# A change to a kernel

A Trainium2 kernel in Tile. Each change is traced through the code before it is run; then its result is given, and at the end why.

## The inputs

The reference program's inputs, by name, type and shape:

~~~text
x: float32 [16, 256, 320]
ctx_2048: float32 [16, 256, 512]
fside_S_0: float32 [256]
L0_xattn_Wq: float32 [320, 320]
L0_xattn_Wk: float32 [512, 320]
L0_xattn_Wv: float32 [512, 320]
L0_xattn_Wk_ip: float32 [512, 320]
L0_xattn_Wv_ip: float32 [512, 320]
L0_xattn_Wout: float32 [320, 320]
L0_xattn_bout: float32 [320]
L1_xattn_W_q: float32 [320, 320]
L1_xattn_W_k: float32 [512, 320]
L1_xattn_W_v: float32 [512, 320]
L1_xattn_W_k_ip: float32 [512, 320]
L1_xattn_W_v_ip: float32 [512, 320]
L1_xattn_W_out: float32 [320, 320]
L1_xattn_b_out: float32 [320]
~~~

## The kernel

This version passes the check below. Lines that stand in the diff are not repeated here, as marked.

~~~python
from contextlib import ExitStack
import concourse.bass as bass
import concourse.tile as tile
from concourse import mybir
from concourse.masks import make_identity
from concourse._compat import with_exitstack
F32 = mybir.dt.float32
FR = mybir.dt.float32r
AF = mybir.ActivationFunctionType
ALU = mybir.AluOpType
AX = mybir.AxisListType
PSUM = bass.MemoryType.PSUM
DRAM = bass.MemoryType.DRAM
B = 16
S = 256
H = 20
HP = 24
D = 16
CP = 384
E = 512
T0 = 77
NIP = 4
T1 = S - NIP
DUP = S // 2 - NIP
SCALE = 0.25
EPS2 = 1e-24
NG = H // 4
KS0 = 127
KS1 = 100
XROW = 48
@with_exitstack
def xattn2(
    ctx: ExitStack,
    tc: tile.TileContext,
    xT_d: bass.AP,
    cT_d: bass.AP,
    cip_d: bass.AP,
    cipT_d: bass.AP,
    mk_d: bass.AP,
    wq0_d: bass.AP,
    wk0_d: bass.AP,
    wki0_d: bass.AP,
    wv0_d: bass.AP,
    wvi0_d: bass.AP,
    wo0_d: bass.AP,
    bo0_d: bass.AP,
    wq1_d: bass.AP,
    wk1_d: bass.AP,
    wki1_d: bass.AP,
    wv1_d: bass.AP,
    wvi1_d: bass.AP,
    wo1_d: bass.AP,
    bo1_d: bass.AP,
    ind0_d: bass.AP,
    ind1_d: bass.AP,
    tmask_d: bass.AP,
    bmask_d: bass.AP,
    out_d: bass.AP,
):
    nc = tc.nc
    f = lambda ap: ap.bitcast(F32)
    mm = nc.tensor.matmul
    def dma(out, in_):
        nc.sync.dma_start(*(f(ap) if ap.dtype == FR else ap for ap in (out, in_)))
    def after(late, early):
        tc.add_manual_dep(
            late.ins,
            early.ins.name,
            mybir.DependencyInfo(mybir.DependencyClass.NoSync, mybir.DependencyReason.DATA),
            reason="order in a bank",
        )
# ... lines 72 to 79 stand in the diff
    nc.scalar.copy(ident_r, ident)
    mk = const.tile([128, 8], F32, tag="mk", name="mk")
    dma(mk, mk_d)
    bo = const.tile([128, 2, 3], F32, tag="bo", name="bo")
    dma(bo[:, 0, :], bo0_d)
    dma(bo[:, 1, :], bo1_d)
    tmask = const.tile([128, 3], F32, tag="tmask", name="tmask")
    dma(tmask, tmask_d)
    bmask = const.tile([128, CP], F32, tag="bmask", name="bmask")
    dma(bmask, bmask_d)
    vip = const.tile([64, CP], F32, tag="vip", name="vip")
    kd = [dram.tile([B, 3, CP, S], F32, name=f"kd{l}") for l in range(2)]
    vd = dram.tile([B, 128, 5 * H * 32], F32, name="vd")
    gd = dram.tile([B, 128, 7 * 128], F32, name="gd")
    md = dram.tile([B, 2, 79, S], F32, name="md")
    def load_w(pool, w_d, n, tag, keep=None):
        rows = w_d.shape[0]
        kt = rows // 128
        raw = pool.tile([128, 4, CP], F32, tag="wraw", name="wraw", bufs=2)[:, :kt, :n]
        dma(raw, w_d.rearrange("(k p) n -> p k n", p=128))
        hl = (keep or pool).tile([128, 2, kt, n], FR, tag=tag, name=tag, bufs=1)
        nc.scalar.copy(hl[:, 0], raw)
        nc.vector.tensor_sub(hl[:, 1], raw, f(hl[:, 0]))
        return hl
    def prod(out, lhs, rhs, kt, lsel, rsel):
        terms = [(k, a, b) for k in range(kt) for a, b in ((0, 0), (0, 1), (1, 0))]
        first = last = None
        for i, (k, a, b) in enumerate(terms):
            last = mm(out, lsel(lhs, a, k), rsel(rhs, b, k), start=i == 0, stop=i == len(terms) - 1)
            first = first or last
        return first, last
    with tc.tile_pool(name="p1", bufs=2) as p1:
        wk0 = load_w(p1, wk0_d, CP, "wk0")
        wki0 = load_w(p1, wki0_d, CP, "wki0")
        wk1 = load_w(p1, wk1_d, CP, "wk1")
        wv0 = load_w(p1, wv0_d, 320, "wv0")
        wvi0 = load_w(p1, wvi0_d, 320, "wvi0")
        wv1 = load_w(p1, wv1_d, 320, "wv1")
        cipT = p1.tile([128, 4, 64], F32, tag="cipT", name="cipT", bufs=1)
        dma(cipT, cipT_d.rearrange("(k p) n -> p k n", p=128))
        cip = p1.tile([128, 2, 4, 64], FR, tag="cip", name="cip", bufs=1)
        nc.scalar.copy(cip[:, 0], cipT)
        nc.vector.tensor_sub(cip[:, 1], cipT, f(cip[:, 0]))
        kip = p1.tile([128, 2, 3, 64], FR, tag="kip", name="kip", bufs=1)
        wki1 = load_w(p1, wki1_d, CP, "wtmp")
        kp = bank("G")
        prev = None
        for m in range(3):
            o = kp[:, m * 64 : (m + 1) * 64]
            a, z = prod(o, wki1, cip, 4, lambda t, s, k: t[:, s, k, m * 128 : (m + 1) * 128], lambda t, s, k: t[:, s, k, :])
            if prev is not None:
                after(a, prev)
            prev = z
        kpv = kp[:, :192].rearrange("p (m n) -> p m n", n=64)
        nc.scalar.copy(kip[:, 0], kpv)
        nc.vector.tensor_sub(kip[:, 1], kpv, f(kip[:, 0]))
        wvi1 = load_w(p1, wvi1_d, CP, "wtmp")
        vp = bank("G")
        prod(vp[:64, :CP], cip, wvi1, 4, lambda t, s, k: t[:, s, k, :], lambda t, s, k: t[:, s, k, :])
        nc.vector.tensor_copy(vip, vp[:64, :CP])
        cipn = p1.tile([64, E], F32, tag="cipn", name="cipn", bufs=1)
        dma(cipn, cip_d)
        sq = p1.tile([64, E], F32, tag="sq", name="sq", bufs=1)
        nc.vector.tensor_mul(sq, cipn, cipn)
        nrm = p1.tile([64, 1], F32, tag="nrm", name="nrm", bufs=1)
        nc.vector.tensor_reduce(nrm, sq, axis=AX.X, op=ALU.add)
        nc.scalar.activation(nrm, nrm, AF.Sqrt)
        nc.vector.tensor_scalar_max(nrm, nrm, 1e-12)
        nc.vector.reciprocal(nrm, nrm)
        dg = p1.tile([64, 64], F32, tag="dg", name="dg", bufs=1)
        nc.vector.tensor_scalar_mul(dg, ident[:64, :64], nrm)
        ones = p1.tile([64, 128], F32, tag="ones", name="ones", bufs=1)
        nc.vector.memset(ones, 1.0)
        rp = bank("G")
        mm(rp[:, :64], ones, dg, start=True, stop=True)
        rn = p1.tile([128, 64], F32, tag="rn", name="rn", bufs=1)
        nc.vector.tensor_copy(rn, rp[:, :64])
        vst = [p1.tile([128, 5, H, 32], F32, tag=f"vst{i}", name=f"vst{i}", bufs=1) for i in range(2)]
        gst = [p1.tile([128, 7, 128], FR, tag=f"gst{i}", name=f"gst{i}", bufs=1) for i in range(2)]
        mst = [p1.tile([79, 2, S], FR, tag=f"mst{i}", name=f"mst{i}", bufs=1) for i in range(2)]
        ind0 = p1.tile([2, S], F32, tag="ind0", name="ind0", bufs=1)
        dma(ind0, ind0_d)
        ind0r = p1.tile([2, S], FR, tag="ind0r", name="ind0r", bufs=1)
        nc.scalar.copy(ind0r, ind0)
        for i in range(2):
            nc.gpsimd.memset(vst[i], 0.0)
            for t, c in ((0, 0), (1, 1), (4, 2)):
                nc.vector.tensor_scalar_add(vst[i][:, t, :, 16], vst[i][:, t, :, 16], tmask[:, c : c + 1])
            for t in (2, 3):
                nc.vector.memset(vst[i][:, t, :, 16], 1.0)
            nc.gpsimd.memset(f(gst[i]), 0.0)
            nc.gpsimd.memset(f(mst[i]), 0.0)
            dma(mst[i][77:79, 0, :], ind0r)
        for c in range(B // 2):
            craw = p1.tile([128, 4, 2 * S], F32, tag="craw", name="craw", bufs=1)
            dma(
                craw, cT_d[:, 2 * c * S : 2 * (c + 1) * S].rearrange("(k p) n -> p k n", p=128)
            )
            ct = p1.tile([128, 2, 4, 2, S], FR, tag="ct", name="ct")
            flat = ct.rearrange("p s k b t -> p s k (b t)")
            nc.scalar.copy(flat[:, 0], craw)
            nc.vector.tensor_sub(flat[:, 1], craw, f(flat[:, 0]))
            for l in range(2):
                kst = [p1.tile([128, 3, 2, S], FR, tag=f"kst{s}", name=f"kst{s}") for s in range(2)]
                for m in range(3):
                    ms = slice(m * 128, (m + 1) * 128)
                    parts = ((wk0, 0, 78, 0), (wki0, 76, S, 1)) if l == 0 else ((wk1, 0, T1, 0),)
                    for w, lo, hi, skip in parts:
                        n = hi - lo
                        kp = bank("ST"[m % 2])[:, : 2 * n]
                        prod(kp, w, ct, 4, lambda t, s, k: t[:, s, k, ms], lambda t, s, k: t[:, s, k, :, lo:hi])
                        ov = kp.rearrange("p (b t) -> p b t", b=2)[:, :, skip:]
                        o = slice(lo + skip, hi)
                        nc.scalar.copy(kst[0][:, m, :, o], ov)
                        nc.vector.tensor_sub(kst[1][:, m, :, o], ov, f(kst[0][:, m, :, o]))
                if l == 1:
                    for s in range(2):
                        nc.gpsimd.tensor_copy(
                            kst[s][:, :, :, T1:],
                            f(kip[:, s, :, 8 * c : 8 * (c + 1)]).rearrange("p m (b n) -> p m b n", b=2),
                        )
                for b in range(2):
                    for r, s in ((0, 0), (1, 0), (2, 1)):
                        dma(
                            kd[l][2 * c + b, r].rearrange("(m p) t -> p m t", p=128), kst[s][:, :, b, :]
                        )
            for b in range(2):
                bb = 2 * c + b
                V, G, M = vst[b], gst[b], mst[b]
                for t, w, lo, sc in (
                    (0, wv0, 0, tmask[:, 0:1]),
                    (1, wvi0, 0, tmask[:, 1:2]),
                    (2, wvi0, 128, 1.0),
# ... lines 213 to 219 stand in the diff
                    nc.scalar.activation(
                        V[:, t, :, 0:16], vp[:, :320].rearrange("p (h d) -> p h d", d=D), AF.Copy, scale=sc
                    )
                gp = []
                for lo in (0, DUP):
                    g = bank("P")
                    prod(
                        g[:, :S], ct, ct, 4, lambda x, s, k: x[:, s, k, b, lo : lo + 128], lambda x, s, k: x[:, s, k, b, :]
                    )
                    gp.append(g)
                ga, gb = gp
                rnb = rn[:, 4 * bb : 4 * bb + 4].unsqueeze(1).to_broadcast([128, H, NIP])
                nc.vector.tensor_mul(
                    V[:, 3, :, 17:21], ga[:, T1:S].unsqueeze(1).to_broadcast([128, H, NIP]), rnb
                )
                nc.vector.scalar_tensor_tensor(
                    V[:, 4, :, 17:21],
                    gb[:, T1:S].unsqueeze(1).to_broadcast([128, H, NIP]),
                    tmask[:, 2:3],
                    rnb,
                    op0=ALU.mult,
                    op1=ALU.mult,
                )
                dma(vd[bb].rearrange("p (t h e) -> p t h e", t=5, h=H), V)
                nc.scalar.activation(M[:T0, 0, T0:], ga[:T0, T0:S], AF.Copy, scale=0.5)
                nc.vector.scalar_tensor_tensor(
                    M[:T0, 1, T0:], ga[:T0, T0:S], 0.5, f(M[:T0, 0, T0:]), op0=ALU.mult, op1=ALU.subtract
                )
                dma(md[bb].rearrange("s p t -> p s t"), M)
                nc.scalar.copy(G[:, 0, :], ga[:, 0:128])
                nc.scalar.copy(G[:, 1, 4:], ga[:, 128:T1])
                nc.scalar.activation(G[:, 2, :], gb[:, 0:128], AF.Copy, scale=tmask[:, 2:3])
                nc.scalar.activation(G[:, 3, 4:], gb[:, 128:T1], AF.Copy, scale=tmask[:, 2:3])
                nc.vector.tensor_sub(G[:, 4, :], ga[:, 0:128], f(G[:, 0, :]))
                nc.vector.scalar_tensor_tensor(
                    G[:, 5, :], gb[:, 0:128], tmask[:, 2:3], f(G[:, 2, :]), op0=ALU.mult, op1=ALU.subtract
                )
                nc.vector.tensor_scalar_mul(G[:, 5, :], f(G[:, 5, :]), 2.0)
                nc.vector.scalar_tensor_tensor(
                    G[:, 6, 4:], gb[:, 128:T1], tmask[:, 2:3], f(G[:, 3, 4:]), op0=ALU.mult, op1=ALU.subtract
                )
                dma(gd[bb], G.rearrange("p g n -> p (g n)"))
    wp = ctx.enter_context(tc.tile_pool(name="wp", bufs=1))
    NR = 2
    qs = [[wp.tile([128, 4, S], FR, tag=f"qs{l}{i}", name=f"qs{l}{i}") for i in range(NR)] for l in range(2)]
    ks = [[wp.tile([128, 4, S], FR, tag=f"ks{l}{i}", name=f"ks{l}{i}") for i in range(NR)] for l in range(2)]
    kip = [wp.tile([48, 4, 32], F32, tag=f"kip{i}", name=f"kip{i}") for i in range(2)]
    with tc.tile_pool(name="p2", bufs=1) as p2:
        wq = [load_w(p2, w, CP, f"wq{l}", wp) for l, w in enumerate((wq0_d, wq1_d))]
        wo = [load_w(p2, w, CP, f"wo{l}", wp) for l, w in enumerate((wo0_d, wo1_d))]
        ind1 = p2.tile([4, 4, S], F32, tag="ind1", name="ind1")
        dma(ind1, ind1_d)
        ind1r = p2.tile([4, 4, S], FR, tag="ind1r", name="ind1r")
        nc.scalar.copy(ind1r, ind1)
        for i in range(NR):
            nc.gpsimd.memset(f(qs[1][i]), 0.0)
            nc.gpsimd.memset(f(ks[1][i]), 0.0)
            dma(ks[1][i][96:100], ind1r)
    zone = wp.tile([128, 32], F32, tag="zone", name="zone")
    nc.vector.memset(zone, 0.0)
    nc.vector.memset(zone[:, 21:22], 4.0)
    for i in range(2):
        nc.gpsimd.memset(kip[i], 0.0)
    pip = [wp.tile([128, 8, 32], F32, tag=f"pip{i}", name=f"pip{i}") for i in range(2)]
    hsn = [wp.tile([128, 3, 8, 2, 16], F32, tag=f"hsn{i}", name=f"hsn{i}") for i in range(2)]
    for i in range(2):
        nc.gpsimd.memset(pip[i], 0.0)
        nc.gpsimd.memset(hsn[i], 0.0)
    w2 = ctx.enter_context(tc.tile_pool(name="w2", bufs=2))
    def split(src, name, eng):
        hl = w2.tile([128, 2, 3, S], FR, tag="hl", name=name)
        nc.scalar.copy(hl[:, 0], src)
        eng.tensor_sub(hl[:, 1], src, f(hl[:, 0]))
        return hl
    def project(w, a, evac):
        for m in range(3):
# ... lines 296 to 324 stand in the diff
            prod(sf[:, : T0 + 1], qh, kt, 3, lambda x_, s, k: x_[:, s, k, t * 128 : (t + 1) * 128], lambda x_, s, k: x_[:, s, k, :])
            mx = w2.tile([128, 1], F32, tag="mx", name="mx")
            nc.vector.tensor_reduce(mx, sp, axis=AX.X, op=ALU.max)
            nc.vector.tensor_scalar_mul(mx, mx, -SCALE)
            tp = w2.tile([128, T0], F32, tag="tp", name="tp")
            zs = w2.tile([128, 1], F32, tag="zs", name="zs")
# ... lines 331 to 498 stand in the diff
        u = small(1, "u")
        nc.vector.tensor_mul(u, nt[:, :, :, 16], nt[:, :, :, 16])
        nc.vector.scalar_tensor_tensor(u, u, EPS2, nt[:, :, :, 21], op0=ALU.mult, op1=ALU.max)
        r = small(1, "r")
        nc.scalar.activation(r, u, AF.Ln)
        nc.scalar.activation(r, r, AF.Exp, scale=-0.5)
        w = small(1, "w")
        nc.vector.tensor_mul(w, r, r)
        nc.vector.tensor_mul(w, w, u)
        nc.vector.tensor_scalar(w, w, -0.5, 1.5, op0=ALU.mult, op1=ALU.add)
        nc.vector.tensor_mul(r, r, w)
        b4 = lambda t: t.unsqueeze(3).to_broadcast([128, NG, 8, NIP])
        a = small(NIP, "a")
        nc.vector.tensor_mul(a, nt[:, :, :, 17:21], b4(r))
        nc.vector.scalar_tensor_tensor(a, a, 2.0, nt[:, :, :, 22:26], op0=ALU.mult, op1=ALU.add)
        m4 = small(1, "m4")
        nc.vector.tensor_reduce(m4, a, axis=AX.X, op=ALU.max)
        nc.vector.tensor_sub(a, a, b4(m4))
        nc.scalar.activation(a, a, AF.Exp, scale=SCALE)
        z4 = small(1, "z4")
        nc.vector.tensor_reduce(z4, a, axis=AX.X, op=ALU.add)
        nc.vector.reciprocal(z4, z4)
        nc.vector.tensor_mul(z4, z4, mk.unsqueeze(1).to_broadcast([128, NG, 8]))
        pi = pip[b % 2]
# ... lines 523 to 529 stand in the diff
        nc.gpsimd.tensor_copy(sel, ident[:64, 4 * b : 4 * b + 4].unsqueeze(1).to_broadcast([64, 32, NIP]))
# ... lines 531 to 536 stand in the diff
                hn[:, :n, :, par],
                nt[:, par::2, :, 0:16],
                rz[:, par::2].unsqueeze(3).to_broadcast([128, n, 8, 16]),
            )
        def extra(hT):
            for p in range(3):
# ... lines 543 to 555 stand in the diff
    "wq1", "wk1", "wki1", "wv1", "wvi1", "wo1", "bo1",
    "ind0", "ind1", "tmask", "bmask",
]
def _layout(np, inputs):
    a = {k: np.asarray(v) for k, v in inputs.items()}
    x, c = a["x"], a["ctx_2048"]
    def cols_dh(w):
        w = w.reshape(w.shape[0], H, D).transpose(0, 2, 1)
        return np.pad(w, ((0, 0), (0, 0), (0, HP - H))).reshape(w.shape[0], CP)
    def rows(w):
        return np.pad(w, ((0, CP - w.shape[0]), (0, 0)))
    def by_slot(w):
        w = np.pad(w.reshape(NG, 4, D, -1), ((0, 1), (0, 0), (0, 0), (0, 0)))
        return w.reshape(3, 2, 4, D, -1).transpose(0, 2, 1, 3, 4).reshape(CP, -1)
    def bias(v):
        return np.pad(v, (0, CP - v.shape[0])).reshape(3, 128).T
    p = np.arange(128)
    t = np.arange(S)
    o = {
        "xT": np.pad(x.transpose(0, 2, 1), ((0, 0), (0, CP - 320), (0, 0))),
        "cT": c.transpose(2, 0, 1).reshape(E, B * S),
        "cip": c[:, T1:].reshape(B * NIP, E),
        "cipT": c[:, T1:].reshape(B * NIP, E).T,
        "mk": np.tile(a["fside_S_0"].reshape(8, 32).T, (4, 1)),
    }
    for l, n in enumerate(("L0_xattn_W", "L1_xattn_W_")):
        o[f"wq{l}"] = rows(cols_dh(a[n + "q"]))
        o[f"wk{l}"] = cols_dh(a[n + "k"])
        o[f"wv{l}"] = a[n + "v"]
        o[f"wki{l}"] = cols_dh(a[n + "k_ip"])
        o[f"wvi{l}"] = a[n + "v_ip"]
        o[f"wo{l}"] = np.pad(by_slot(a[n + "out"]), ((0, 0), (0, CP - 320)))
        o[f"bo{l}"] = bias(a["L0_xattn_bout" if l == 0 else "L1_xattn_b_out"])
    o["wvi1"] = by_slot(a["L1_xattn_W_v_ip"].T).T
    o["ind0"] = -np.stack([t < T0, t >= T0]).astype(np.float32)
    o["ind1"] = -np.repeat(np.eye(4, dtype=np.float32)[:, :, None], S, axis=2)
    o["tmask"] = np.stack([p < T0, p >= T0, p >= NIP], axis=1).astype(np.float32)
    r = np.arange(CP)
    group = 2 * (r // 128) + (r % 32) // 16
    o["bmask"] = (
        (p[:, None] // 32 == (r % 128)[None] // 32) & ((p[:, None] % 32) // 4 == group[None])
    ).astype(np.float32)
    return [np.ascontiguousarray(o[k], dtype=np.float32) for k in _ORDER]
def kernel(**inputs):
    import numpy as _np
    import concourse.bacc as _bacc
    from concourse.bass_utils import run_bass_kernel_spmd as _run
    nc = _bacc.Bacc("TRN2", target_bir_lowering=False, num_devices=1)
    arrays, args = {}, []
    for name, a in zip(_ORDER, _layout(_np, inputs)):
        arrays[f"in_{name}_dram"] = a
        args.append(nc.dram_tensor(f"in_{name}_dram", a.shape, F32, kind="ExternalInput").ap())
    args.append(nc.dram_tensor("out_0_dram", (B, CP, S), F32, kind="ExternalOutput").ap())
    with tile.TileContext(nc) as tc:
        xattn2(tc, *args)
    r = _run(nc, [arrays], core_ids=[0])
    got = r.results[0]["out_0_dram"]
    return _np.ascontiguousarray(got[:, :320].transpose(0, 2, 1))
~~~

## The check

Each version is built for the chip and then run in the instruction-level simulator with its race detector on. The run must end, and the outputs must be finite and agree with the reference within bounds. A version can fail by a data race, a semaphore race, a deadlock, NaN or inf, wrong values, a read of memory that it has not written, or a refusal by the build. The simulator fills memory that was never written with NaN and refuses most reads of bytes that still belong to an earlier tile. Tile gives a tile its slot at its first write; tiles of one tag take their slots in the order in which the code first writes them, while other ready work may be reordered; a deadlock over slots is found when the kernel is built. The race detector takes semaphore waits and drains, with what follows from them, as order. Queue order serves between TensorE's matmuls and transposes, except in the row-tile case below; on another engine it does not order a compute instruction's write after an earlier compute instruction's read, whatever the distance. It also counts as data races, when nothing orders them, two engines on one PSUM bank and 32-partition quadrant, reads included; two matmuls from different row tiles of one tiling mode into one bank and quadrant; and two Pool instructions in which different Q7 cores both read or both write the same 16 partitions, the cores being counted from each operand's start partition. A wait on an engine's compute instruction covers its earlier compute instructions. Most reads of SBUF or PSUM bytes last written under another tensor's name are refused, padding included.

## Change 1, to the kernel above

~~~diff
--- before.py
+++ after.py
@@ -72,8 +72,9 @@
     const = ctx.enter_context(tc.tile_pool(name="const", bufs=1))
     dram = ctx.enter_context(tc.tile_pool(name="dram", bufs=1, space=DRAM))
     ps = ctx.enter_context(tc.tile_pool(name="ps", bufs=2, space=PSUM))
+    BANKS = {"G": 1, "Y": 1}
     def bank(tag):
-        return ps.tile([128, 512], F32, tag=tag, name=tag)
+        return ps.tile([128, 512], F32, tag=tag, name=tag, bufs=BANKS.get(tag, 2))
     ident = const.tile([128, 128], F32, tag="ident", name="ident")
     make_identity(nc, ident)
     ident_r = const.tile([128, 128], FR, tag="ident_r", name="ident_r")
@@ -213,7 +214,7 @@
                     (3, wv1, 0, 1.0),
                     (4, wv1, DUP, tmask[:, 2:3]),
                 ):
-                    vp = bank("G")
+                    vp = bank("GY"[t % 2])
                     prod(
                         vp[:, :320], ct, w, 4, lambda x, s, k: x[:, s, k, b, lo : lo + 128], lambda x, s, k: x[:, s, k, :]
                     )
@@ -296,29 +297,32 @@
             pp = bank("G")[:, :S]
             prod(pp, w, a, 3, lambda t, s, k: t[:, s, k, m * 128 : (m + 1) * 128], lambda t, s, k: t[:, s, k, :])
             evac(m, pp)
-    def queries(l, a, b):
+            yield 1000
+    def queries(l, a):
         qh = w2.tile([128, 2, 3, S], FR, tag="q", name="q", bufs=1)
         def evac(m, pp):
             nc.scalar.copy(qh[:, 0, m], pp)
             nc.vector.tensor_sub(qh[:, 1, m], pp, f(qh[:, 0, m]))
-        project(wq[l], a, evac)
+        yield from project(wq[l], a, evac)
         qd = dram.tile([3, CP, S], F32, tag=f"qd{l}", name=f"qd{l}", bufs=2)
         for r, s in ((0, 0), (1, 1), (2, 0)):
             dma(qd[r].rearrange("(m p) t -> p m t", p=128), qh[:, s])
         return qh, qd
     def stack_rows(d):
         return d.rearrange("r (d h) t -> (r d) h t", h=HP)
-    def attend0(b, x):
+    def load_x(b):
+        x = w2.tile([128, 3, S], F32, tag="x", name="x")
+        dma(x, xT_d[b].rearrange("(k p) t -> p k t", p=128))
+        return x
+    def before0(b, x):
         xs = split(x, "xs", nc.gpsimd)
-        qh, qd = queries(0, xs, b)
-        v = w2.tile([128, 3, H, 32], F32, tag="v0", name="v0", bufs=1)
-        dma(v, vd[b].rearrange("p (t h e) -> p t h e", t=5, h=H)[:, 0:3])
+        qh, qd = yield from queries(0, xs)
         kt = w2.tile([128, 2, 3, T0 + 1], FR, tag="kt", name="kt", bufs=1)
         for s, r in ((0, 0), (1, 2)):
             dma(kt[:, s], kd[0][b, r].rearrange("(m p) t -> p m t", p=128)[:, :, : T0 + 1])
         mh = w2.tile([T0, 2, S], FR, tag="mh", name="mh", bufs=1)
         dma(mh, md[b].rearrange("s p t -> p s t")[:T0])
-        tpp = bank("G")
+        tps = []
         for t in range(2):
             sf = bank("G")
             sp = sf[:, :T0]
@@ -331,168 +335,186 @@
             nc.scalar.activation(tp, sp, AF.Exp, bias=mx, scale=SCALE, accum_out=zs)
             nc.vector.reciprocal(zs, zs)
             nc.vector.tensor_scalar_mul(tp, tp, zs)
-            nc.tensor.transpose(tpp[:T0, t * 128 : (t + 1) * 128], tp, ident)
-        tph = w2.tile([T0, 2, S], FR, tag="tph", name="tph", bufs=1)
+            tps.append(tp)
+            yield 1000
+        tpp = bank("G")
+        for t in range(2):
+            nc.tensor.transpose(tpp[:T0, t * 128 : (t + 1) * 128], tps[t], ident)
+        tph = w2.tile([T0, 2, S], FR, tag="tph", name="tph")
         nc.scalar.copy(tph[:, 0], tpp[:T0, :S])
         nc.vector.tensor_sub(tph[:, 1], tpp[:T0, :S], f(tph[:, 0]))
+        yield 500
         rs = w2.tile([128, 2, S], FR, tag="rs", name="rs")
+        rp = bank("G").rearrange("p (t q) -> p t q", t=2)
+        prev = None
         for t in range(2):
-            rp = bank("G")[:, :S]
-            mm(rp, mh[:, 0, t * 128 : (t + 1) * 128], tph[:, 1], start=True, stop=False)
-            mm(rp, mh[:, 1, t * 128 : (t + 1) * 128], tph[:, 0], start=False, stop=True)
-            nc.scalar.copy(rs[:, t], rp)
-        hn = hsn[0]
-        for g in range(NG):
-            hs = slice(4 * g, 4 * g + 4)
-            i = (b * NG + g) % NR
-            Q, K = qs[0][i], ks[0][i]
-            dma(Q[0:XROW], stack_rows(qd)[:, hs])
-            dma(K[0:XROW], stack_rows(kd[0][b])[:, hs])
-            dma(Q[XROW : XROW + T0], tph[:, 0:1].to_broadcast([T0, 4, S]))
-            dma(K[XROW:KS0], md[b, 0].unsqueeze(1).to_broadcast([79, 4, S]))
-            mn = w2.tile([128, 2, 2, 4], FR, tag="mn0", name="mn0")
+            a = mm(rp[:, t], mh[:, 0, t * 128 : (t + 1) * 128], tph[:, 1], start=True, stop=False)
+            if prev is not None:
+                after(a, prev)
+            prev = mm(rp[:, t], mh[:, 1, t * 128 : (t + 1) * 128], tph[:, 0], start=False, stop=True)
+        nc.scalar.copy(rs, rp)
+        yield 500
+        return x, qd, tph, rs
+    def maxima0(b, g, qd, tph):
+        hs = slice(4 * g, 4 * g + 4)
+        i = (b * NG + g) % NR
+        Q, K = qs[0][i], ks[0][i]
+        dma(Q[0:XROW], stack_rows(qd)[:, hs])
+        dma(K[0:XROW], stack_rows(kd[0][b])[:, hs])
+        dma(Q[XROW : XROW + T0], tph[:, 0:1].to_broadcast([T0, 4, S]))
+        dma(K[XROW:KS0], md[b, 0].unsqueeze(1).to_broadcast([79, 4, S]))
+        mn = w2.tile([128, 2, 2, 4], FR, tag="mn0", name="mn0")
+        for t in range(2):
+            for p in range(2):
+                sp = bank("S").rearrange("p (h t) -> p h t", h=2)
+                for j in range(2):
+                    mm(
+                        sp[:, j],
+                        Q[: XROW + T0, 2 * p + j, t * 128 : (t + 1) * 128],
+                        K[: XROW + T0, 2 * p + j],
+                        start=True,
+                        stop=True,
+                    )
+                nc.vector.tensor_reduce(mn[:, t, 0, 2 * p : 2 * p + 2], sp[:, :, :T0], axis=AX.X, op=ALU.max)
+                nc.vector.tensor_reduce(mn[:, t, 1, 2 * p : 2 * p + 2], sp[:, :, T0:], axis=AX.X, op=ALU.max)
+                yield 230
+        mp = bank("G")
+        for t in range(2):
+            mm(mp[:8, t * 128 : (t + 1) * 128], mn[:, t].rearrange("p a h -> p (a h)"), ident_r, start=True, stop=True)
+        mt = w2.tile([8, S], FR, tag="mt0", name="mt0")
+        nc.scalar.copy(mt, mp[:8, :S])
+        mdr = dram.tile([2, 4, S], F32, tag="mdr", name="mdr", bufs=3)
+        dma(mdr.rearrange("a h t -> (a h) t"), mt)
+        dma(Q[XROW + T0 : KS0], mdr)
+        yield 200
+        return Q, K
+    def heads0(b, g, Q, K, rs, v, hn):
+        P = [w2.tile([128, 2, 2, S], F32, tag="P0", name="P0", bufs=3) for _ in range(2)]
+        for p in range(2):
             for t in range(2):
-                for p in range(2):
-                    sp = bank("S").rearrange("p (h t) -> p h t", h=2)
-                    for j in range(2):
-                        mm(
-                            sp[:, j],
-                            Q[: XROW + T0, 2 * p + j, t * 128 : (t + 1) * 128],
-                            K[: XROW + T0, 2 * p + j],
-                            start=True,
-                            stop=True,
-                        )
-                    nc.vector.tensor_reduce(mn[:, t, 0, 2 * p : 2 * p + 2], sp[:, :, :T0], axis=AX.X, op=ALU.max)
-                    nc.vector.tensor_reduce(mn[:, t, 1, 2 * p : 2 * p + 2], sp[:, :, T0:], axis=AX.X, op=ALU.max)
-            mp = bank("G")
-            for t in range(2):
-                mm(mp[:8, t * 128 : (t + 1) * 128], mn[:, t].rearrange("p a h -> p (a h)"), ident_r, start=True, stop=True)
-            mt = w2.tile([8, S], FR, tag="mt0", name="mt0")
-            nc.scalar.copy(mt, mp[:8, :S])
-            mdr = dram.tile([2, 4, S], F32, tag="mdr", name="mdr", bufs=3)
-            dma(mdr.rearrange("a h t -> (a h) t"), mt)
-            dma(Q[XROW + T0 : KS0], mdr)
-            P = [w2.tile([128, 2, 2, S], F32, tag="P0", name="P0", bufs=3) for _ in range(2)]
-            for p in range(2):
-                for t in range(2):
-                    st = bank("T").rearrange("p (h t) -> p h t", h=2)
-                    mm(st, ident_r, rs[:, t : t + 1].to_broadcast([128, 2, S]), start=True, stop=False)
-                    two = [
-                        mm(
-                            st[:, j],
-                            K[:KS0, 2 * p + j, t * 128 : (t + 1) * 128],
-                            Q[:KS0, 2 * p + j],
-                            start=False,
-                            stop=j == 1,
-                        )
-                        for j in range(2)
-                    ]
-                    after(two[1], two[0])
-                    nc.scalar.activation(P[p][:, t], st, AF.Exp, scale=SCALE)
-            pv = bank("P")
-            prev = None
-            for vt, t, o in ((0, 0, 0), (1, 0, S), (2, 1, S)):
-                this = []
+                st = bank("T").rearrange("p (h t) -> p h t", h=2)
+                mm(st, ident_r, rs[:, t : t + 1].to_broadcast([128, 2, S]), start=True, stop=False)
+                two = [
+                    mm(
+                        st[:, j],
+                        K[:KS0, 2 * p + j, t * 128 : (t + 1) * 128],
+                        Q[:KS0, 2 * p + j],
+                        start=False,
+                        stop=j == 1,
+                    )
+                    for j in range(2)
+                ]
+                after(two[1], two[0])
+                nc.scalar.activation(P[p][:, t], st, AF.Exp, scale=SCALE)
+                yield 450
+        pv = bank("P")
+        prev = None
+        for vt, t, o in ((0, 0, 0), (1, 0, S), (2, 1, S)):
+            this = []
+            for s in range(4):
+                this.append(
+                    mm(
+                        pv[32 * s : 32 * s + 32, o : o + S],
+                        v[:, vt, 4 * g + s],
+                        P[s // 2][:, t, s % 2],
+                        start=vt < 2,
+                        stop=vt != 1,
+                    )
+                )
+            if vt == 1:
                 for s in range(4):
-                    this.append(
-                        mm(
-                            pv[32 * s : 32 * s + 32, o : o + S],
-                            v[:, vt, 4 * g + s],
-                            P[s // 2][:, t, s % 2],
-                            start=vt < 2,
-                            stop=vt != 1,
-                        )
-                    )
-                if vt == 1:
-                    for s in range(4):
-                        after(this[s], prev[s])
-                prev = this
-            nt = w2.tile([128, 2, 8, 32], F32, tag="nt0", name="nt0")
-            nc.vector.transpose(nt.rearrange("p a f c -> p (a f c)"), pv)
-            rz = w2.tile([128, 2, 8], F32, tag="rz0", name="rz0")
-            nc.vector.reciprocal(rz, nt[:, :, :, 16])
-            nc.vector.tensor_mul(rz[:, 1], rz[:, 1], mk)
-            tmp = w2.tile([128, 2, 8, 16], F32, tag="tmp", name="tmp")
-            nc.vector.tensor_mul(tmp, nt[:, :, :, 0:16], rz.unsqueeze(3).to_broadcast([128, 2, 8, 16]))
-            nc.gpsimd.tensor_add(hn[:, g // 2, :, g % 2], tmp[:, 0], tmp[:, 1])
-        return finish(0, hn, x, None)
+                    after(this[s], prev[s])
+            prev = this
+            yield 500
+        nt = w2.tile([128, 2, 8, 32], F32, tag="nt0", name="nt0")
+        nc.vector.transpose(nt.rearrange("p a f c -> p (a f c)"), pv)
+        rz = w2.tile([128, 2, 8], F32, tag="rz0", name="rz0")
+        nc.vector.reciprocal(rz, nt[:, :, :, 16])
+        nc.vector.tensor_mul(rz[:, 1], rz[:, 1], mk)
+        tmp = w2.tile([128, 2, 8, 16], F32, tag="tmp", name="tmp")
+        nc.vector.tensor_mul(tmp, nt[:, :, :, 0:16], rz.unsqueeze(3).to_broadcast([128, 2, 8, 16]))
+        nc.gpsimd.tensor_add(hn[:, g // 2, :, g % 2], tmp[:, 0], tmp[:, 1])
     def finish(l, hn, resid, extra):
         hT = w2.tile([128, 3, S], F32, tag="hT", name="hT", bufs=1)
         for p in range(3):
             nc.vector.transpose(hT[:, p], hn[:, p].rearrange("p f r d -> p (f r d)"))
         if extra is not None:
-            extra(hT)
+            yield from extra(hT)
         hh = split(hT, "hh", nc.vector)
         y = resid if l else w2.tile([128, 3, S], F32, tag="y", name="y")
         def evac(m, pp):
             nc.vector.scalar_tensor_tensor(
                 y[:, m], pp, bo[:, l, m : m + 1], resid[:, m], op0=ALU.add, op1=ALU.add
             )
-        project(wo[l], hh, evac)
+        yield from project(wo[l], hh, evac)
         return y
-    def attend1(b, x):
-        xs = split(x, "xs1", nc.gpsimd)
-        _, qd = queries(1, xs, b)
-        v = w2.tile([128, 2, H, 32], F32, tag="v1", name="v1", bufs=1)
-        dma(v, vd[b].rearrange("p (t h e) -> p t h e", t=5, h=H)[:, 3:5])
-        gm = w2.tile([128, 7, 128], FR, tag="gm", name="gm", bufs=1)
-        dma(gm, gd[b].rearrange("p (g n) -> p g n", n=128))
-        nt = w2.tile([128, NG, 8, 32], F32, tag="nt1", name="nt1", bufs=1)
-        for g in range(NG):
-            hs = slice(4 * g, 4 * g + 4)
-            i = (b * NG + g) % NR
-            Q, K = qs[1][i], ks[1][i]
-            dma(Q[0:XROW], stack_rows(qd)[:, hs])
-            dma(K[0:XROW], stack_rows(kd[1][b])[:, hs])
-            ki = kip[g % 2]
-            nc.gpsimd.tensor_copy(ki[:, :, 22:26], f(K[0:XROW, :, T1:S]))
-            mn = w2.tile([128, 2, 4], FR, tag="mn1", name="mn1")
-            for t in range(2):
-                for p in range(2):
-                    sp = bank("S").rearrange("p (h t) -> p h t", h=2)
-                    for j in range(2):
-                        mm(
-                            sp[:, j],
-                            Q[:96, 2 * p + j, t * 128 : (t + 1) * 128],
-                            K[:96, 2 * p + j],
-                            start=True,
-                            stop=True,
-                        )
-                    nc.vector.tensor_reduce(mn[:, t, 2 * p : 2 * p + 2], sp[:, :, :T1], axis=AX.X, op=ALU.max)
-            mp = bank("G")
-            for t in range(2):
-                mm(mp[:4, t * 128 : (t + 1) * 128], mn[:, t], ident_r, start=True, stop=True)
-            mt = w2.tile([4, 1, S], FR, tag="mt1", name="mt1")
-            nc.scalar.copy(mt[:, 0], mp[:4, :S])
-            dma(Q[96:KS1], mt.to_broadcast([4, 4, S]))
-            P = [w2.tile([128, 2, 2, S], F32, tag="P1", name="P1", bufs=3) for _ in range(2)]
-            wt = [w2.tile([128, 2, 2, S], F32, tag="wt", name="wt", bufs=3) for _ in range(2)]
+    def maxima1(b, g, qd):
+        hs = slice(4 * g, 4 * g + 4)
+        i = (b * NG + g) % NR
+        Q, K = qs[1][i], ks[1][i]
+        dma(Q[0:XROW], stack_rows(qd)[:, hs])
+        dma(K[0:XROW], stack_rows(kd[1][b])[:, hs])
+        ki = kip[i]
+        nc.gpsimd.tensor_copy(ki[:, :, 22:26], f(K[0:XROW, :, T1:S]))
+        mn = w2.tile([128, 2, 4], FR, tag="mn1", name="mn1")
+        for t in range(2):
             for p in range(2):
-                for t, lo in ((0, 0), (1, DUP)):
-                    st = bank("T").rearrange("p (h t) -> p h t", h=2)
-                    for j in range(2):
-                        mm(st[:, j], K[:KS1, 2 * p + j, lo : lo + 128], Q[:KS1, 2 * p + j], start=True, stop=True)
-                    nc.scalar.activation(P[p][:, t], st, AF.Exp, scale=SCALE)
-                ph = w2.tile([128, 2, 2, S], FR, tag="ph", name="ph")
-                nc.scalar.activation(ph, P[p], AF.Copy, scale=0.5)
-                nc.gpsimd.tensor_sub(wt[p], P[p], f(ph))
-                for t, blocks in ((0, ((0, 0), (2, 1), (4, 0), (5, 1))), (1, ((1, 0), (3, 1), (6, 1)))):
-                    yp = bank("G").rearrange("p (h t) -> p h t", h=2)
-                    for n, (gb, kt) in enumerate(blocks):
-                        mm(yp, gm[:, gb], ph[:, kt], start=n == 0, stop=n == len(blocks) - 1)
-                    nc.vector.tensor_mul(wt[p][:, t], yp, wt[p][:, t])
-                nc.gpsimd.tensor_add(wt[p][:, 0], wt[p][:, 0], wt[p][:, 1])
-            pv = bank("P")
-            for n in range(4):
-                for s in range(4):
-                    o = pv[32 * s : 32 * s + 32, :S]
-                    if n == 0:
-                        mm(o, ki[:, s], f(Q[:XROW, s]), start=True, stop=False)
-                    elif n < 3:
-                        mm(o, v[:, n - 1, 4 * g + s], P[s // 2][:, n - 1, s % 2], start=False, stop=False)
-                    else:
-                        mm(o, zone, wt[s // 2][:, 0, s % 2], start=False, stop=True)
-            nc.vector.transpose(nt[:, g].rearrange("p f c -> p (f c)"), pv[:, :S])
+                sp = bank("S").rearrange("p (h t) -> p h t", h=2)
+                for j in range(2):
+                    mm(
+                        sp[:, j],
+                        Q[:96, 2 * p + j, t * 128 : (t + 1) * 128],
+                        K[:96, 2 * p + j],
+                        start=True,
+                        stop=True,
+                    )
+                nc.vector.tensor_reduce(mn[:, t, 2 * p : 2 * p + 2], sp[:, :, :T1], axis=AX.X, op=ALU.max)
+                yield 230
+        mp = bank("G")
+        for t in range(2):
+            mm(mp[:4, t * 128 : (t + 1) * 128], mn[:, t], ident_r, start=True, stop=True)
+        mt = w2.tile([4, 1, S], FR, tag="mt1", name="mt1")
+        nc.scalar.copy(mt[:, 0], mp[:4, :S])
+        dma(Q[96:KS1], mt.to_broadcast([4, 4, S]))
+        yield 200
+        return Q, K, ki
+    def heads1(b, g, Q, K, ki, v, gm, nt):
+        P = [w2.tile([128, 2, 2, S], F32, tag="P1", name="P1", bufs=3) for _ in range(2)]
+        wt = [w2.tile([128, 2, 2, S], F32, tag="wt", name="wt", bufs=3) for _ in range(2)]
+        phs = []
+        for p in range(2):
+            for t, lo in ((0, 0), (1, DUP)):
+                st = bank("T").rearrange("p (h t) -> p h t", h=2)
+                for j in range(2):
+                    mm(st[:, j], K[:KS1, 2 * p + j, lo : lo + 128], Q[:KS1, 2 * p + j], start=True, stop=True)
+                nc.scalar.activation(P[p][:, t], st, AF.Exp, scale=SCALE)
+                yield 230
+            ph = w2.tile([128, 2, 2, S], FR, tag="ph", name="ph")
+            nc.scalar.activation(ph, P[p], AF.Copy, scale=0.5)
+            nc.gpsimd.tensor_sub(wt[p], P[p], f(ph))
+            phs.append(ph)
+        pv = bank("P")
+        for n in range(3):
+            for s in range(4):
+                o = pv[32 * s : 32 * s + 32, :S]
+                if n == 0:
+                    mm(o, ki[:, s], f(Q[:XROW, s]), start=True, stop=False)
+                else:
+                    mm(o, v[:, n - 1, 4 * g + s], P[s // 2][:, n - 1, s % 2], start=False, stop=False)
+            yield 500
+        for p in range(2):
+            for t, blocks in ((0, ((0, 0), (2, 1), (4, 0), (5, 1))), (1, ((1, 0), (3, 1), (6, 1)))):
+                yp = bank("Y").rearrange("p (h t) -> p h t", h=2)
+                for n, (gb, kt) in enumerate(blocks):
+                    mm(yp, gm[:, gb], phs[p][:, kt], start=n == 0, stop=n == len(blocks) - 1)
+                nc.vector.tensor_mul(wt[p][:, t], yp, wt[p][:, t])
+                yield 800
+            nc.gpsimd.tensor_add(wt[p][:, 0], wt[p][:, 0], wt[p][:, 1])
+        for s in range(4):
+            mm(pv[32 * s : 32 * s + 32, :S], zone, wt[s // 2][:, 0, s % 2], start=False, stop=True)
+        nc.vector.transpose(nt[:, g].rearrange("p f c -> p (f c)"), pv[:, :S])
+        yield 500
+    def after1(b, nt, x):
         small = lambda n, t: w2.tile([128, NG, 8] + ([n] if n > 1 else []), F32, tag=t, name=t, bufs=1)
         rz = small(1, "rz1")
         nc.vector.reciprocal(rz, nt[:, :, :, 16])
@@ -523,7 +545,7 @@
         nc.vector.tensor_mul(
             pi[:, :, : NG * NIP].rearrange("p f (g n) -> p g f n", n=NIP), a, b4(z4)
         )
-        pT = w2.tile([128, S], F32, tag="pT", name="pT")
+        pT = w2.tile([128, S], F32, tag="pT", name="pT", bufs=1)
         nc.vector.transpose(pT, pi.rearrange("p f c -> p (f c)"))
         bp = bank("G")
         sel = w2.tile([64, 32, NIP], F32, tag="sel", name="sel", bufs=1)
@@ -531,6 +553,7 @@
         mm(bp[:, :CP], sel.rearrange("p a n -> p (a n)"), vip, start=True, stop=True)
         bd = w2.tile([128, CP], F32, tag="bd", name="bd", bufs=1)
         nc.vector.tensor_mul(bd, bp[:, :CP], bmask)
+        yield 700
         hn = hsn[1]
         for par, n in ((0, 3), (1, 2)):
             nc.vector.tensor_mul(
@@ -543,13 +566,55 @@
                 ip = bank("G")[:, :S]
                 mm(ip, bd[:, p * 128 : (p + 1) * 128], pT, start=True, stop=True)
                 nc.vector.tensor_add(hT[:, p], hT[:, p], ip)
-        return finish(1, hn, x, extra)
-    for b in range(B):
-        x = w2.tile([128, 3, S], F32, tag="x", name="x")
-        dma(x, xT_d[b].rearrange("(k p) t -> p k t", p=128))
-        x1 = attend0(b, x)
-        y = attend1(b, x1)
+                yield 430
+        y = yield from finish(1, hn, x, extra)
         dma(out_d[b].rearrange("(k p) t -> p k t", p=128), y)
+    ready = {}
+    def first():
+        pre = yield from before0(0, load_x(0))
+        for b in range(B):
+            x, qd, tph, rs = pre
+            if b + 1 < B:
+                xn = load_x(b + 1)
+            v = w2.tile([128, 3, H, 32], F32, tag="v0", name="v0", bufs=1)
+            dma(v, vd[b].rearrange("p (t h e) -> p t h e", t=5, h=H)[:, 0:3])
+            hn = hsn[0]
+            nxt = yield from maxima0(b, 0, qd, tph)
+            for g in range(NG):
+                cur = nxt
+                if g + 1 < NG:
+                    nxt = yield from maxima0(b, g + 1, qd, tph)
+                yield from heads0(b, g, *cur, rs, v, hn)
+                if g == 2 and b + 1 < B:
+                    pre = yield from before0(b + 1, xn)
+            x1 = yield from finish(0, hn, x, None)
+            xs = split(x1, "xs1", nc.gpsimd)
+            _, qd1 = yield from queries(1, xs)
+            ready[b] = x1, qd1
+            yield 0
+    def second():
+        for b in range(B):
+            x, qd = ready.pop(b)
+            v = w2.tile([128, 2, H, 32], F32, tag="v1", name="v1", bufs=1)
+            dma(v, vd[b].rearrange("p (t h e) -> p t h e", t=5, h=H)[:, 3:5])
+            gm = w2.tile([128, 7, 128], FR, tag="gm", name="gm", bufs=1)
+            dma(gm, gd[b].rearrange("p (g n) -> p g n", n=128))
+            nt = w2.tile([128, NG, 8, 32], F32, tag="nt1", name="nt1", bufs=1)
+            nxt = yield from maxima1(b, 0, qd)
+            for g in range(NG):
+                cur = nxt
+                if g + 1 < NG:
+                    nxt = yield from maxima1(b, g + 1, qd)
+                yield from heads1(b, g, *cur, v, gm, nt)
+            yield from after1(b, nt, x)
+    A0, A1, LEAD = 42000.0, 44000.0, 1.35
+    streams = [[first(), 0.0, A0], [second(), LEAD, A1]]
+    while streams:
+        st = min(streams, key=lambda t: t[1])
+        try:
+            st[1] += next(st[0]) / st[2]
+        except StopIteration:
+            streams.remove(st)
 _ORDER = [
     "xT", "cT", "cip", "cipT", "mk",
     "wq0", "wk0", "wki0", "wv0", "wvi0", "wo0", "bo0",
~~~

### Trace

**1. The diff, hunk by hunk.**
- `bank`: PSUM tags "G" and "Y" get one bank each; "S", "T" and "P" keep two.
- Phase 1: `vp` alternates "GY".
- `project`, `queries`, `before0`: become generators. `tpp` moves after the `sf` loop, `tph` goes from 1 to 2 slots, and `rp` becomes one tile.
- `attend0` splits into `maxima0` and `heads0`; `finish` becomes a generator; `attend1` splits into `maxima1`, `heads1` and `after1`. `yp` moves to "Y", and `kip` is indexed by `i`.
- `pT` goes to 1 slot, with yields in `after1` and `extra`.
- The driver: `first()` and `second()` are interleaved by weighted virtual time.

**2. PSUM banks.** G 1 + Y 1 + S 2 + T 2 + P 2 = 8 banks of 2 KiB, which is all that the Trainium skill gives a partition. Phase 1 needs "P" twice at once (`gp`), and two exist. This fits.

**3. SBUF space, in bytes per partition.**
- `const`: 512+512+32+32+32+1536+1536 = 4192.
- `wp`: `qs` 16384, `ks` 16384, `kip` 1024, `wq` and `wo` 36864, `zone` 128, `pip` 2048, `hsn` 6144, giving 78976.
- `w2`, first part: hl 12288, q 6144, x 6144, y 6144, kt 1888, mh 2048, mx and zs 128, tp 640, tph 4096, rs 4096, mn0 128, mt0 2048, P0 12288, nt0 4096, rz0 128, tmp 2048, hT 3072, v0 7680. Sum 75104.
- `w2`, second part: v1 5120, gm 3584, nt1 5120, mn1 64, mt1 2048, P1 12288, wt 12288, ph 8192, the one-wide smalls 960, a 640, pT 1024, sel 512, bd 1536. Sum 53376.

The total is 4192 + 78976 + 128480 = 211648. The usable size is about 208 KiB = 212992. It fits, with about 1.3 KiB spare.

**4. Is a "G" tile held across a yield, now that there is one slot?** In `project`, `evac(m, pp)` precedes `yield 1000`. `sf` is read before its yield. `tpp`, `rp`, `mp`, `bp` and `ip` are all evacuated before the next yield. No trace-order overlap of two G tiles exists. One condition stays attached: each evacuation must itself be able to run. The evacuation in `finish(0)` writes `y`, which needs a slot of its own, so step 8 follows that.

**5. Accumulation in shared banks.** `rp` puts two groups into one bank in different columns. `after(a, prev)` puts the second group's start after the first group's end, so the clear of written-bits harms nothing. `pv` in `heads1` keeps order per column strip: four strips in four quadrants, each started once at n == 0. "P" holds at most one `pv` per stream, so two slots serve.

**6. Virtual cost per batch.**
- `before0`: 3×1000 + 2×1000 + 500 + 500 = 6000.
- `maxima0`: 4×230 + 200 = 1120, five times: 5600.
- `heads0`: 4×450 + 3×500 = 3300, five times: 16500.
- `finish(0)` 3000, `queries(1)` 3000.

`first()` therefore spends 34100 per batch, divided by 42000: 0.8119.

- `maxima1`: 1120, five times: 5600.
- `heads1`: 4×230 + 3×500 + 4×800 + 500 = 6120, five times: 30600.
- `after1`: 700 + 3×430 + 3000 = 4990.

`second()` spends 41190 per batch, divided by 44000: 0.9361. The first stream is thus the faster one and gains about 0.124 per batch.

**7. Does `ready.pop(b)` find its key?** Batch 0 is ready at 40100/42000 = 0.955, and the second stream starts at 1.35. Since the first stream gains, the key always exists. This closes at the driver's `min`.

**8. Does the growing lead outrun a pool?** `y = resid if l else w2.tile([128, 3, S], F32, tag="y", name="y")` has the pool default, `bufs=2`. Tile y(b) is written in `finish(0)`, and stays live until `dma(out_d[b]...)` at the end of `after1(b)`, because `resid` there is the same tile.
- The first evacuation of y(b) is traced at 34100(b+1)/42000 for b up to 14. The end of the second stream's batch k is at 1.35 + 0.93614(k+1).
- y(2): written at 2.436; y(0) ends at 2.286. Free.
- y(3): written at 3.248; y(1) ends at 3.222. Free, by 0.025.
- y(4): written at 170500/42000 = 4.0595; y(2) ends at 1.35 + 123570/44000 = 4.158. Not free.

y(3) is still to be used by batch 3 of the second stream. Three `y` tiles are live in trace order over two slots.

**9. Can the scheduler work around it by delaying y(4)?** At 4.0595 the second stream has traced batch 2 up to `yield 700` (resumed at 1.35 + 118580/44000 = 4.045; next resume 4.0609). Still to come for y(2) are `extra`, with three `ip = bank("G")`, then `project(wo[1], ...)`, with three more G tiles, then the output DMA.
- The first stream's `pp = bank("G")[:, :S]` for y(4), m = 0 comes earlier in the code than all of these. Tiles of one tag are first written in code order, so those `ip` and `pp` must follow it.
- That `pp` can be released only by `evac`, the `scalar_tensor_tensor` into `y[:, m]`, which waits for a `y` slot.
- The slot comes from y(2), whose last accesses need the later G tiles; "G" has one slot.

The cycle is complete: G held, evacuation waits on `y`, y(2) waits on G. Giving y(3)'s slot does not help, since batch 3 of the second stream also needs later G tiles.

**10. Other pools up to that point.**
- `qd1`: qd1(4) is written at 176500/42000... corrected: at 6000 + 34100×5 = 176500, so 4.202; qd1(2)'s last `maxima1` is traced well before. Free.
- `hT` has one slot and the second stream holds it over the three `yield 430`. Its windows are 2.189–2.218, 3.125–3.154 and 4.061–4.090. The first stream's writes fall at 0.812, 1.624, 2.436, 3.248 and 4.0595. None falls inside so far.
- `hl` has one live tile per stream over two slots. `qd0`: batch b's and batch b+1's, in the `dram` pool. `tph`, `rs`, `x`: two live at most.
- `q`: both users lie in `first()`, one after the other.

No earlier block appears among these.

**11. Operands.** `kip[i]` with i = (5b+g) % 2 pairs with the `Q, K` of the same i; `maxima1(g+1)` writes the other index before `heads1(g)`. Columns outside 22:26 keep the memset zeros. `ki` is written by Pool from SBUF, not PSUM. No illegal operand was found.

**12. Weighing.** The space and bank totals hold, and the remaining accesses have writers. The slot cycle at y(4) follows from fixed Python arithmetic, independent of run-time timing, and slot deadlocks are found when the kernel is built. It precedes any simulation. The forecast is a deadlock over "y" and "G".

Verdict before the run: it deadlocks (chance of passing: 5 in 100).

### Result

The version deadlocked.

~~~text
DeadlockException: Deadlock detected!
Tile x_8002 (needed by I-8003, InstDMACopy from kernel.py::64) is waiting for a slot of tag 'x' (without tag= or offset=, a tile's tag is its name) of pool 'w2' (bufs=2); all of that tag's slots are held by x_5898, x_6943.
Tile kt_9600 (needed by I-9601, InstDMACopy from kernel.py::64) is waiting for a slot of tag 'kt' (without tag= or offset=, a tile's tag is its name) of pool 'w2' (bufs=1); all of that tag's slots are held by kt_8555.
Tile mh_9603 (needed by I-9604, InstDMACopy from kernel.py::64) is waiting for a slot of tag 'mh' (without tag= or offset=, a tile's tag is its name) of pool 'w2' (bufs=1); all of that tag's slots are held by mh_8558.
Tile sel_10240 (needed by I-10241, InstTensorCopy from kernel.py::552) is waiting for a slot of tag 'sel' (without tag= or offset=, a tile's tag is its name) of pool 'w2' (bufs=1); all of that tag's slots are held by sel_9005.
Tile y_7821 (needed by I-7832, InstTensorScalarPtr from kernel.py::446) is waiting for a slot of tag 'y' (without tag= or offset=, a tile's tag is its name) of pool 'w2' (bufs=2); all of that tag's slots are held by y_5733, y_6777.
Tile G_7839 (needed by I-7840, InstMatmult from kernel.py::567) is waiting for a slot of tag 'G' (without tag= or offset=, a tile's tag is its name) of pool 'ps' (bufs=1); all of that tag's slots are held by G_7822.
Tile v0_9040 (needed by I-9041, InstDMACopy from kernel.py::64) is waiting for a slot of tag 'v0' (without tag= or offset=, a tile's tag is its name) of pool 'w2' (bufs=1); all of that tag's slots are held by v0_8004.
Tile v1_9165 (needed by I-9166, InstDMACopy from kernel.py::64) is waiting for a slot of tag 'v1' (without tag= or offset=, a tile's tag is its name) of pool 'w2' (bufs=1); all of that tag's slots are held by v1_7935.
[cut]
~~~

## Trying a fix

Steps 8 and 9 found this: y_7821 is y(4), blocked by y_5733 and y_6777, and `ip` tile G_7839 waits behind G_7822, the `pp` awaiting y_7821's evacuation. The pace line lets the lead grow; equal pace per batch is needed, since a third 3072-byte `y` does not fit.

~~~diff
--- before.py
+++ after.py
@@ -608,5 +608,5 @@
                 yield from heads1(b, g, *cur, v, gm, nt)
             yield from after1(b, nt, x)
-    A0, A1, LEAD = 42000.0, 44000.0, 1.35
+    A0, A1, LEAD = 34100.0, 41190.0, 1.35
     streams = [[first(), 0.0, A0], [second(), LEAD, A1]]
     while streams:
~~~

Both streams now take 1.0 per batch. y(b) is written at b+1, after y(b-2) ends at b+0.35; y(15), at 15.824, follows y(13) at 15.35. Batch b is ready at b+1.176, before b+1.35. The second stream's `hT` windows, at fractions 0.246 to 0.277, miss the first's writes. Space is unchanged. The risk left is a race or wrong value that the deadlock hid. Chance of passing: 84 in 100.

The patched version passed the check.

The run confirms that the repaced streams build and simulate correctly; the patched version was not run on a chip. It cures the fault and keeps the interleaving and the bank split, giving up only the growing lead. "equal pace per batch is needed" is too strong: a small drift within the slots over 16 batches would also do. "`y_7821` is y(4)" is inferred, for the message names no batch. No other place needs mending.

## Why change 1 failed

The deciding rule is a stated Tile rule: tiles of one tag are first written in code order. An excess lead in `y` therefore cannot be put off past the one-slot "G" tiles traced after it. Before the change `attend1(b)` ran to the end, and its store was traced, before the next `attend0`, with two G banks.

On a chip. The build stops while the instructions are being ordered, so no program exists and nothing reaches a chip.

The trace in hindsight. The forecast was right, and for the real cause. Step 8 decided it, and step 9 closed the cycle through the single G bank. The message shows both links. The recounted costs, the `hT` windows and the byte total of 211648 agree with the code. The patched version's pass answers the doubts on space, banks and operands for the simulator, since it keeps those lines.

To carry over. When two generators are interleaved by virtual cost, compute each one's time per batch, and check over all batches that the producer's lead stays within the slots of the tile handed over. Where the evacuation of a PSUM tile writes that tile, and the consumer needs later tiles of the same PSUM tag before it is done, an excess lead can close a cycle.
